# A change to a kernel

A Trainium2 kernel in raw Bass. Each change is traced through the code before it is run; then its result is given, and at the end why.

## The inputs

The reference program's inputs, by name, type and shape:

~~~text
L0_attn_x: float32 [8, 256, 128]
L0_attn_Wq: float32 [1024, 128]
L0_attn_Wk: float32 [1024, 128]
L0_attn_Wv: float32 [2048, 128]
L0_attn_Wb: float32 [16, 128]
L0_attn_Wa: float32 [16, 128]
L0_attn_A_log: float32 [16]
L0_attn_dt_bias: float32 [16]
L0_attn_Wo: float32 [128, 2048]
L0_attn_conv_q: float32 [1024, 4]
L0_attn_conv_k: float32 [1024, 4]
L0_attn_conv_v: float32 [2048, 4]
L0_ffn_weight: float32 [128, 128]
L1_attn_wq: float32 [128, 128]
L1_attn_wk: float32 [32, 128]
L1_attn_wv: float32 [32, 128]
L1_attn_wo: float32 [128, 128]
L1_ffn_Wr: float32 [8, 128]
L1_ffn_Wg: float32 [8, 512, 128]
L1_ffn_Wu: float32 [8, 512, 128]
L1_ffn_Wd: float32 [8, 128, 512]
~~~

## The kernel

This version passes the check below. Parts that the changes do not touch are left out, as marked.

~~~python
# ... lines 1 to 7 stand in the diff
ALU = mybir.AluOpType
ACT = mybir.ActivationFunctionType
AX = mybir.AxisListType
NB, T, D = 8, 256, 128
H, DK, DV = 16, 64, 128
NE, DFF = 8, 512
NP = NB // 2
NT = 16
GH = 2
NG = H // GH
NJ = GH * 4
NN = NP * NG
RK = 10
LAG = 9
# ... lines 22 to 28 left out
def program(nc, x_d, wqkv_d, conv_d, wab_d, gate_d, wo_d, sgn_d, lay2_d, wex_d,
            ident_d, bmask_d, emask_d, lmask_d, sel_d, reset_d, out_d):
    with ExitStack() as ctx:
        def sb(name, shape, dt=F32):
            return ctx.enter_context(nc.sbuf_tensor(name, shape, dt))
        def sem(name):
            return ctx.enter_context(nc.semaphore(name))
        D2 = [ctx.enter_context(nc.psum_tensor(f"pair{i}", [128, 1024], F32)) for i in range(2)]
        bank = [D2[i // 2][:, 512 * (i % 2):512 * (i % 2) + 512] for i in range(4)]
        bank += [ctx.enter_context(nc.psum_tensor(f"bank{i}", [128, 512], F32)) for i in range(4, 8)]
        X = sb("X", [128, NT, 128])
        ident = sb("ident", [128, 128])
        identb = sb("identb", [128, 128], BF16)
        emask = sb("emask", [128, 256])
        emaskb = sb("emaskb", [128, 2, 128], BF16)
# ... lines 44 to 46 left out
        cst = sb("cst", [128, 1])
        nh = sb("nh", [128, 8])
        conv = sb("conv", [128, 32, 4])
        WQ = sb("WQ", [128, 6144])
# ... lines 51 to 66 stand in the diff
        YP = sb("YP", [128, NJ, 64])
        XP = sb("XP", [128, NJ, 64])
# ... lines 69 to 75 left out
        ones = sb("ones", [128, 32])
        spare = sb("spare", [128, 2])
# ... lines 78 to 83 stand in the diff
        QN = sb("QN", [128, 2, 4, H])
        Vt = sb("V", [128, 4, GH, 4, 128])
        U = sb("U", [128, GH, 4, 128])
# ... lines 87 to 90 left out
        et = sb("et", [128, 2, 512])
        qb = sb("qb", [128, 2, 512])
        xT = sb("xnT", [128, 3, 512])
        xn = sb("xn", [128, 4, 128])
# ... lines 95 to 100 stand in the diff
        lay2 = kyf[:, 0:LAY2]
        awq, awk, awv, awo, wr = (kyf[:, o:o + k] for o, k in ((0, 128), (128, 32), (160, 32), (192, 128), (320, 8)))
# ... lines 103 to 106 left out
        QT = [a.bitcast(BF16).rearrange("p (x m t) -> p x m t", x=2, m=4) for a in (SM[:, 3072:5120], SM[:, 0:2048], WQ[:, 4096:6144])]
# ... lines 108 to 143 left out
        POS = [PPf[:, 280 + 16 * i:296 + 16 * i].bitcast(U32).rearrange("p (k t) -> p k t", k=2) for i in range(2)]
        IW = [PPf[:, 312 + NS * i:312 + NS * i + NS].bitcast(U32) for i in range(2)]
# ... lines 146 to 152 stand in the diff
            sem(f"s_n{n}") for n in ("st", "ag", "var", "rs", "xn", "tr", "xT"))
        s_kproj, s_kcopy, s_ktap, s_kconv, s_kfin, s_ksq, s_ksel = (
            sem(f"s_k{n}") for n in ("proj", "copy", "tap", "conv", "fin", "sq", "sel"))
# ... lines 156 to 164 stand in the diff
        s_u1p, s_u1, s_v2p, s_v2, s_u2p, s_u2 = (sem(f"s_{n}") for n in ("u1p", "u1", "v2p", "v2", "u2p", "u2"))
        s_o, s_osq, s_ot, s_ms, s_mt, s_r1, s_r2, s_wo, s_x = (
            sem(f"s_{n}") for n in ("o", "osq", "ot", "ms", "mt", "r1", "r2", "wo", "x"))
        s_sgn, s_sgp, s_sgx = sem("s_sgn"), sem("s_sgp"), sem("s_sgx")
        s_one = sem("s_one")
        s_pp, s_p1, s_py, s_p2, s_p3, s_vz = (sem(f"s_{n}") for n in ("pp", "p1", "py", "p2", "p3", "vz"))
        s_un, s_em = [sem("s_un0"), sem("s_un1")], [sem("s_em0"), sem("s_em1")]
        s_tp, s_cm, s_ct, s_cq, l_mx, s_sm, s_dc, s_eo, s_xa = (
            sem(n) for n in ("s_tp", "s_cm", "s_ct", "s_cq", "l_mx", "s_sm", "s_dc", "s_eo", "s_xa"))
        RD, RD4 = 34, 17
        s_rp, s_lg, s_rd, s_re, s_rk, s_rkd, s_ix2 = (sem(f"s_{n}") for n in ("rp", "lg", "rd", "re", "rk", "rkd", "ix2"))
        l_sc, l_xs, l_w, l_ys, l_g = (sem("l_sc0"), sem("l_sc1")), [sem(f"l_xs{k}") for k in range(NX)], [sem(f"l_w{k}") for k in range(6)], [
            sem(f"l_ys{k}") for k in range(3)], [sem(f"l_g{k}") for k in range(4)]
        s_et, s_xt, s_g, s_u, s_rg, s_h, s_y, s_ye, s_xo = (sem(f"s_{n}") for n in ("et", "xt", "g", "u", "rg", "h", "y", "ye", "xo"))
        def ct_of(t):
            return (1 - t % 2) * 8 + (t // 2) % 8
        def squares_of(t):
            return (et, vc)[t // 2 % 2][:, t % 2, :] if t < NK0 else kc[:, t % 2, :]
        def ky_of(t):
            return (ky, vy)[t // 2 % 2 if t < NK0 else 0][:, t % 2]
        def kc_of(t):
# ... lines 186 to 191 stand in the diff
            return bank[1 if hh and n < NN - 3 else 6]
        def wbank(n, hh):
# ... lines 194 to 196 left out
        def mask(lv, q):
            return lmask[q, lv:lv + 1, :].to_broadcast([q.stop - q.start, NJ, 64])
# ... lines 199 to 202 left out
        ALL = slice(0, 128)
# ... lines 204 to 206 left out
                  (("at", 0, 1), ("sg", 2, 2), ("at", 1, 1), ("at", 2, 2), ("sg", 3, 0), ("at", 3, 1), ("ex", 0, 0), ("ex", 1, 0),
                   ("ex", 2, 2), ("ex", 3, 1))]
# ... lines 209 to 216 stand in the diff
            if p < NP - 1:
                GAP[NG * p + 21] = ("norm", ("sg", p))
                GAP[NG * p + 22] = ("signed", p)
        GAP[35] = ("norm", ("at", 0))
        GAP[NN + LAG - 1] = ("norm", ("at", 1))
        def gap(s, kind):
            k, v = GAP[s] if s in GAP else (None, None)
# ... lines 224 to 258 left out
        for q, b, per in ((1, 2, 6), (2, 11, 3), (3, 27, 3)):
# ... lines 260 to 334 left out
        def emptied(item):
# ... lines 336 to 344 left out
            if kind == "signed":
                return s_sgx, NP
            return {"router": s_lg, "rank": s_rkd, "T": s_xt, "Y": s_ye, "G": s_rg, "U": s_h}[kind], item[1] + 1
        def free(item):
            k = bank_of(item)
            i = TURNS[k].index(item)
            if i:
# ... lines 352 to 358 stand in the diff
        @block.sync
        def _(e):
            e.dma_start(X[:, :, :], x_d.rearrange("b (c p) d -> p (b c) d", p=128)).then_inc(l_x, 16)
            e.dma_start(ident[:, :], ident_d).then_inc(l_id, 16)
# ... lines 363 to 369 left out
            e.dma_start(lmask[:, :, :], lmask_d[:, 4:6, :]).then_inc(l_mask, 16)
# ... lines 371 to 395 stand in the diff
                    e.dma_start(FB[64 * hh:64 * hh + 64, sl, :],
                                fscr[p % 2, GH * g + hh:GH * g + hh + 1, :].to_broadcast([64, 512])).then_inc(s_fb[sl], 16)
            def blocks(n):
                e.wait_ge(s_am, 6 * n + 6)
# ... lines 400 to 412 left out
            def clear():
                e.wait_ge(s_set, NS_SET - 1)
                z = idle[:, 0:256].bitcast(F32)
                for S in range(2):
                    e.dma_start(xs_d[S].rearrange("(i p) c -> p i c", p=128), z.unsqueeze(1).to_broadcast([128, NS, 128])).then_inc(l_zero, 16)
            def replicate(q, k):
# ... lines 419 to 428 stand in the diff
                        e.wait_ge(s_wo, 2 * NN)
# ... lines 430 to 438 left out
            def item(kind, *a):
# ... lines 440 to 447 left out
                elif kind == "load":
# ... lines 449 to 452 left out
                    else:
                        e.wait_ge(l_rep[3], 16 * len(REP))
                        e.wait_ge(s_p3, 2 * NP)
# ... lines 456 to 470 left out
                elif kind == "out":
# ... lines 472 to 494 stand in the diff
                if n >= NN - 3:
# ... lines 496 to 501 left out
        def _(e):
            def norm(key, b, sm, value):
# ... lines 504 to 507 left out
                if i:
                    e.wait_ge(s_nxT, i)
# ... lines 510 to 513 left out
            def gap_wait(s):
# ... lines 515 to 518 left out
                if key is not None:
                    e.wait_ge(s_nxT, NI[key] + 1)
                p = gap(s, "signed")
                if p is not None:
# ... lines 523 to 537 stand in the diff
                if t % 16 == 0:
                    e.wait_ge(s_nxT, NI["l0", p] + 1)
                if t >= NK0:
                    if t % 2:
                        e.wait_ge(s_vtap, 2 * g + 2)
                    else:
                        e.wait_ge(s_am, 6 * g + 5)
                elif t >= 2:
                    e.wait_ge(s_ktap, t - 1)
# ... lines 547 to 549 left out
            def ksel(t):
# ... lines 551 to 556 left out
                ins.then_inc(s_ksel, 1)
            def gates(p):
                if p:
                    e.wait_ge(s_vV, 2 * (NG * p + 2 - LAG) - 1)
# ... lines 561 to 563 left out
            def vproj(v):
# ... lines 565 to 571 stand in the diff
                    else:
                        e.wait_ge(s_ktap, NK0)
                        gap_wait(LAG)
                e.matmul(vbank(v)[:, :], wqkv[:, ct * 128:(ct + 1) * 128], xT[:, (n // NG) % 3, :],
                         start=True, stop=True).then_inc(s_vproj, 1)
            def vtr(v):
                n, hh = v // 2, v % 2
                if hh:
                    e.wait_ge(s_vV, v)
                    if n + 1 < NN:
                        gap_wait(n + 1 + LAG)
                else:
                    e.wait_ge(s_vtap, v + 1)
                e.wait_ge(s_vfin, v + 1)
                for k in range(4):
                    ins = e.transpose(bank[0][:, k * 128:(k + 1) * 128], vc[:, hh, k * 128:(k + 1) * 128], ident[:, :])
# ... lines 588 to 620 stand in the diff
                    e.wait_ge(s_kfin, 2 * n + 2)
                    e.wait_ge(s_kt, n + 1)
                    e.wait_ge(s_ktap, min(2 * (n + LAG) + 2, 2 * NN))
# ... lines 624 to 627 left out
                if n or i:
                    e.wait_ge(s_am, 6 * n + 2 * i)
# ... lines 630 to 636 left out
                ins.then_inc(s_gk, 1)
# ... lines 638 to 745 left out
            def signed_mm(p, b, sm, value):
# ... lines 747 to 749 left out
                e.wait_ge(s_nxT, NI["sg", p] + 1)
# ... lines 751 to 757 left out
            for t in range(NK0):
# ... lines 759 to 767 left out
                if t == 2:
                    e.wait_ge(s_set, NS_SET - 1)
                    for o in (0, 32, 64):
                        e.matmul(bank[7][o:o + 32, :], identb[:, 0:32], idle[:, :], start=True, stop=True)
                    e.matmul(bank[4][:, :], identb[:, :], idle[:, :], start=True, stop=True)
                if t >= 2:
# ... lines 774 to 781 stand in the diff
                e.wait_ge(*free((kind, q)))
                if kind == "Q":
                    e.wait_ge(l_aw, 16)
                    e.wait_ge(s_nxT, NI["at", q] + 1)
# ... lines 786 to 792 left out
            def unit(ch, q, r):
                f, d, t0 = r % 6, D2[ch], 256 * ch
                if r == 0 and q == 0:
                    e.wait_ge(s_am, 6 * NN)
                    if ch == 0:
                        e.wait_ge(s_vV, 2 * NN)
                        e.wait_ge(s_x, 8 * (NN - 3))
                    else:
                        e.wait_ge(s_exp, 3 * NN)
                        e.wait_ge(s_vtap, 2 * NN)
# ... lines 803 to 840 left out
            def values(kind, ch, q, c):
# ... lines 842 to 851 left out
                for t in range(c + 1):
                    for m in range(4):
                        for g in range(4):
                            a = 3 * (g // 2) + EXPU.index((c, t))
                            ins = e.matmul(bank[5][32 * g:32 * g + 32, o:o + 128],
# ... lines 857 to 859 left out
                                           skip_group_check=True)
# ... lines 861 to 874 left out
            def rank(S):
# ... lines 876 to 879 left out
                for t in range(8):
                    ins = e.matmul(b[:, t + 1:9, :], every, Ab[:, t:t + 1, :].to_broadcast([128, 8 - t, 8]), start=False, stop=t == 7,
                                   skip_group_check=True)
# ... lines 883 to 931 left out
            for s in range(LAG, NN + LAG + 3):
# ... lines 933 to 946 stand in the diff
                if gap(s, "lengths") is not None: lengths(gap(s, "lengths"))
                if gap(s, "gates") is not None: gates(s // NG)
                if gap(s, "norm") is not None: norm(gap(s, "norm"), bank[0], s_vV, 2 * g - 1)
                if gap(s, "signed") is not None: signed_mm(gap(s, "signed"), bank[0], s_vV, 2 * g - 1)
# ... lines 951 to 957 stand in the diff
                elif j < 0: fill(2)
                more(s, 4)
                if has_g: vproj(2 * g)
                if has_j: inv_d(j)
                elif j < 0: fill(2)
                if has_g: vproj(2 * g + 1)
                if has_k and s % NG == NG - 1: ksel(2 * s)
# ... lines 965 to 996 left out
        def _(e):
# ... lines 998 to 1019 left out
            def ksq(t):
                e.wait_ge(s_kfin, t + 1)
                if 4 <= t < NK0:
                    e.wait_ge(s_ksel, t - 3)
                e.activation(squares_of(t).rearrange("p (b t) -> p b t", b=2), KQ[:, (t // 2) % RK, :, t % 2, :], ACT.Square).then_inc(s_ksq, 1)
            def vcopy(v):
# ... lines 1026 to 1028 left out
                else:
                    e.wait_ge(s_kfin, NK0)
                e.activation(vy[:, v % 2, :, 3:259], vbank(v)[:, :].rearrange("p (b t) -> p b t", b=2), ACT.Copy).then_inc(s_vcopy, 1)
                if v >= 2:
                    e.wait_ge(s_vtr, v - 1)
                else:
                    e.wait_ge(s_ksel, NK0)
                e.activation(vc[:, v % 2, :], vbank(v)[:, :], ACT.Copy, scale=conv[:, 16 + v % 16, 3:4]).then_inc(s_vtap, 1)
# ... lines 1037 to 1041 left out
            def vV(v):
# ... lines 1043 to 1046 left out
                e.activation(Vt[:, n % 4, hh, :, :], bank[0][:, :].rearrange("p (t n) -> p t n", t=4), ACT.Copy).then_inc(s_vV, 1)
            def gates1(p):
                a = 6 * p
                e.wait_ge(s_gd, 7 * p + 2)
                e.activation(gE, gB, ACT.Abs).then_inc(s_ga, 1)
                e.activation(gl, gx, ACT.Abs).then_inc(s_ga, 1)
                e.wait_ge(s_ga, a + 1)
                e.activation(gE, gE, ACT.Exp, scale=-1.0).then_inc(s_ga, 1)
                e.wait_ge(s_ga, a + 2)
                e.activation(gl, gl, ACT.Exp, scale=-1.0).then_inc(s_ga, 1)
# ... lines 1057 to 1063 stand in the diff
                e.wait_ge(s_gn, p + 1)
# ... lines 1065 to 1087 stand in the diff
                    e.wait_ge(s_u2p, n)
                e.activation(YF[0:64, :, 0:64], YP[0:64], ACT.Copy).then_inc(s_yfc, 1)
                e.activation(YF[64:128, :, 64:128], YP[64:128], ACT.Copy).then_inc(s_yfc, 1)
            def inv_n(n):
                e.wait_ge(s_ic, n + 1)
                e.activation(PP[64:128], wide(bank[4])[64:128], ACT.Copy, scale=-1.0).then_inc(s_in, 1)
            def inv_o(n):
# ... lines 1095 to 1097 left out
                e.activation(YF[0:64, :, 64:128], wide(bank[5])[0:64], ACT.Copy).then_inc(s_yfo, 1)
            def u1(n):
# ... lines 1100 to 1102 left out
                e.activation(U[:, :, 0:4:2, :], bank[6][:, :].rearrange("p (h b n) -> p h b n", h=GH, b=2), ACT.Copy).then_inc(s_u1, 1)
            def u2(n):
                e.wait_ge(s_u2p, n + 1)
                e.activation(U[:, :, 1:4:2, :], bank[6][:, :].rearrange("p (h b n) -> p h b n", h=GH, b=2), ACT.Copy).then_inc(s_u2, 1)
            def ot(n, hh):
# ... lines 1108 to 1111 left out
                e.activation(OT(n)[:, hh, :], obank(n, hh)[:, :], ACT.Copy).then_inc(s_ot, 1)
# ... lines 1113 to 1115 left out
            for t in range(NK0):
                kcopy(t)
                if t == 2:
                    e.wait_ge(l_gate, 16)
                    e.activation(gate[:, 4:5], gate[:, 0:1], ACT.Exp).then_inc(s_gexp, 1)
                if t == NK0 - 1:
                    lengths2(0)
                if t:
# ... lines 1124 to 1131 stand in the diff
                if t == 13:
                    norm(("l0", 1))
                if t == NK0 - 2:
                    lengths1(0)
            ksilu(NK0 - 1)
            ksq(NK0 - 2)
            ksq(NK0 - 1)
# ... lines 1139 to 1145 stand in the diff
                    e.wait_ge(s_pp, 3 * q + 1)
                    if q:
                        e.wait_ge(l_rep[q - 1], 16 * len(REP))
                    else:
                        e.wait_ge(s_ksel, 2 * NN)
                    e.activation(Q1, bank[bank_of((kind, q))][:, :], ACT.Copy).then_inc(s_p1, 1)
                elif kind == "QQ":
                    q, = a
                    e.wait_ge(s_py, 2 * q + 1)
                    e.activation(Q2, Qy, ACT.Copy).then_inc(s_p2, 1)
                elif kind == "K":
                    q, = a
                    e.wait_ge(s_pp, 3 * q + 2)
                    if q == 0:
                        e.wait_ge(s_gk, 3 * 25)
                    elif q == 1:
                        e.wait_ge(s_vconv, 6 * NN)
                    e.activation(K1[q], bank[bank_of((kind, q))][0:32, :], ACT.Copy).then_inc(s_p1, 1)
                elif kind == "KK":
                    q, = a
                    e.wait_ge(s_py, 2 * q + 2)
                    e.activation(K2, Ky[q], ACT.Copy).then_inc(s_p2, 1)
# ... lines 1168 to 1196 left out
                elif kind == "T":
# ... lines 1198 to 1201 left out
                    e.activation(XST[i % 2], bank[7][:, 0:128], ACT.Copy).then_inc(s_xt, 1)
# ... lines 1203 to 1208 left out
                elif kind == "Y":
# ... lines 1210 to 1213 left out
                    e.activation(YB[i % 3], bank[7][:, 0:128], ACT.Copy).then_inc(s_ye, 1)
# ... lines 1215 to 1218 left out
            for s in range(LAG, NN + LAG + 3):
                g, i, j, w = s - LAG, s - LAG - 1, s - LAG - 2, s - LAG - 3
                has_k, has_g, has_i, has_j, has_w = LAG < s < NN, 0 <= g < NN, 0 <= i < NN, 0 <= j < NN, w >= 0
                has_p = LAG <= s < NN - 1
                has_l, p = s % NG == 0 and LAG < s <= NN, s // NG - 1
                has_e = s % NG == NG - 1 and LAG < s < NN
                if has_g: exp(g, 0)
                if 0 <= j - 1 < NN - 3: ot(j - 1, 0)
                if g == NN: vV(2 * g - 1)
                if has_l: lengths2(p)
                if has_g: exp(g, 1)
# ... lines 1230 to 1236 stand in the diff
                if has_k: ksilu(2 * s)
# ... lines 1238 to 1273 left out
        def _(e):
# ... lines 1275 to 1319 left out
            def kconv(t, taps=range(3)):
                if 0 in taps:
                    e.wait_ge(s_kcopy, t + 1)
                    e.wait_ge(s_ktap, t + 1)
                for k in taps:
                    tap(k2(t), ky_of(t), ct_of(t), s_kconv, t, k)
            def vconv(v):
                e.wait_ge(s_vcopy, v + 1)
                e.wait_ge(s_vtap, v + 1)
                for k in range(3):
# ... lines 1330 to 1337 stand in the diff
            def gates2(p, k):
                d = 7 * p
                if k == 0:
                    e.wait_ge(s_ga, 6 * p + 6)
# ... lines 1342 to 1345 left out
                elif k == 2:
                    e.scalar_tensor_tensor(gE, gB, 0.0, gE, ALU.min, ALU.subtract).then_inc(s_gd, 1)
# ... lines 1348 to 1350 left out
                else:
                    e.wait_ge(s_gd, d + 6)
                    e.tensor_scalar(gc[32:48, :], gE, 0.6931471805599453, None, ALU.add).then_inc(s_gd, 1)
# ... lines 1354 to 1375 stand in the diff
                AM = AMt[:, n % 3]
                if i == 0 and n >= 3:
                    e.wait_ge(s_o, 2 * (n - 3) + 2)
# ... lines 1379 to 1385 stand in the diff
                else:
                    ins = e.tensor_tensor(AM[:, hh, :, 256:512].rearrange("p b (k t) -> p b k t", k=2),
                                          G[:, :].rearrange("p (b k t) -> p b k t", b=2, k=2),
                                          E.rearrange("p (b t) -> p b t", b=2).unsqueeze(2).to_broadcast([128, 2, 2, 128]), ALU.mult)
                ins.then_inc(s_am, 1)
# ... lines 1391 to 1407 left out
            def inv_y(n, lv):
# ... lines 1409 to 1411 left out
                e.tensor_tensor(y, y, odd(bank[5][:, :]), ALU.subtract).then_inc(s_iy, 1)
# ... lines 1413 to 1423 left out
            def rms(n):
# ... lines 1425 to 1429 left out
                e.scalar_tensor_tensor(RR[:, 0, :, :], ST[:, :, 0].rearrange("p (h t) -> p t h", h=GH), 1.0 / 128,
                                       QN[:, n // NG % 2, :, GH * (n % NG):GH * (n % NG) + GH], ALU.mult, ALU.add).then_inc(s_r1, 1)
# ... lines 1432 to 1446 left out
            e.memset(cst[:, 0:1], 1.0).then_inc(s_set, 1)
# ... lines 1448 to 1454 left out
            e.tensor_copy(identb[:, :], ident[:, :]).then_inc(s_set, 1)
            norm2(("l0", 0))
            e.memset(idle[:, :], 0.0).then_inc(s_set, 1)
            e.memset(ones[:, :], 1.0).then_inc(s_set, 1)
# ... lines 1459 to 1474 stand in the diff
                    gates1(0)
# ... lines 1476 to 1479 left out
                if t == 10:
                    e.wait_ge(s_set, NS_SET)
                    e.wait_ge(l_mask, 64)
                    for k in range(5):
# ... lines 1484 to 1489 stand in the diff
                my = MY[ch].rearrange("p (a m) -> p a m", m=4)
# ... lines 1491 to 1494 left out
                e.scalar_tensor_tensor(my, mx, -1.0, part(0), ALU.mult, ALU.subtract).then_inc(s_tp, 1)
# ... lines 1496 to 1498 left out
                e.tensor_tensor(part(2), my, part(1), ALU.subtract).then_inc(s_cm, 1)
            def route(S, k):
# ... lines 1501 to 1519 left out
                elif k == 2:
                    e.wait_ge(s_rd, then(e.tensor_tensor(EQ, EQ, first.unsqueeze(1).to_broadcast([128, 8, 8]), ALU.mult)))
# ... lines 1522 to 1630 left out
            for s in range(LAG, NN + LAG + 3):
                g, i, j, w = s - LAG, s - LAG - 1, s - LAG - 2, s - LAG - 3
                has_k, has_g, has_i, has_j, has_w = LAG < s < NN, 0 <= g < NN, 0 <= i < NN, 0 <= j < NN, w >= 0
                has_p = LAG <= s < NN - 1
                has_l, p = s % NG == 0 and LAG < s <= NN, s // NG - 1
                has_e = s % NG == NG - 1 and LAG < s < NN
                has_n = s % NG == NG - 1 and s + 1 < NN
                if has_k: kconv(2 * s)
                for it in PREP0.get(s - 1, []):
                    if it[0] != "V": item(*it)
                if has_l: lengths2(p)
                if has_j: inv_p(j, 1)
                if has_g: am(g, 0)
# ... lines 1644 to 1656 stand in the diff
                if has_k: kconv(2 * s + 1, [1])
                if has_j: inv_y(j, 1)
                more(s, 3)
                if has_k: kconv(2 * s + 1, [2])
                if has_g: am(g, 4)
                if has_g: am(g, 5)
# ... lines 1663 to 1685 left out
        def _(e):
# ... lines 1687 to 1695 left out
            norm(("l0", 0))
# ... lines 1697 to 1708 stand in the diff
                if n:
                    e.wait_ge(s_su, c)
                e.memset(diag, -1.0).then_inc(s_su, 1)
                for k in range(14, 0, -1):
                    c += 1
                    e.wait_ge(s_su, c)
                    e.tensor_tensor(tmp[:, :, 0:k, 0:15 - k], sub[:, :, 0:k, k:k + 1].to_broadcast([128, 2, k, 15 - k]),
                                    sub[:, :, k:k + 1, k + 1:16].to_broadcast([128, 2, k, 15 - k]), ALU.mult).then_inc(s_su, 1)
                    c += 1
                    e.wait_ge(s_su, c)
                    e.tensor_tensor(sub[:, :, 0:k, k + 1:16], sub[:, :, 0:k, k + 1:16], tmp[:, :, 0:k, 0:15 - k],
                                    ALU.subtract).then_inc(s_su, 1)
            def scaled(n):
                e.wait_ge(s_fb[n % 2], 32 * (n // 2) + 32)
                e.wait_ge(s_kfin, 2 * n + 2)
                if n >= 2:
# ... lines 1725 to 1730 stand in the diff
                    e.wait_ge(s_p2, 2 * q + 1)
                    if q:
                        e.wait_ge(l_rep[q - 1], 16 * len(REP))
                    e.tensor_tensor(Q3, Qy, Q2, ALU.subtract).then_inc(s_p3, 1)
                elif kind == "KK":
# ... lines 1736 to 1739 left out
                    e.tensor_tensor(K3, Ky[q], K2, ALU.subtract).then_inc(s_p3, 1)
# ... lines 1741 to 1750 left out
                elif kind == "res":
# ... lines 1752 to 1757 left out
                    for k in range(2):
                        e.indirect_dma_start(GB[t % 4][k], None, ys_d[S], bass.IndirectOffsetOnAxis(ap=POS[S][:, k, t % 8:t % 8 + 1], axis=0)).then_inc(
# ... lines 1760 to 1765 stand in the diff
                if w >= 0:
# ... lines 1767 to 1770 left out
                if s == 34:
                    e.wait_ge(s_gd, 7 * NP)
                    e.wait_ge(s_gk, 3 * 24)
# ... lines 1774 to 1777 left out
                if g == NN:
                    e.wait_ge(s_gk, 3 * NN)
                    e.wait_ge(s_vconv, 6 * NN)
                    e.wait_ge(s_vtap, 2 * NN)
                    e.memset(SM[:, 2048:3072].bitcast(BF16), 1.0)
# ... lines 1783 to 1786 left out
                        ins = e.memset(ONESM[:, m, 8 * m:8 * m + 8], 1.0)
# ... lines 1788 to 1793 stand in the diff
                        for it in tick(t):
# ... lines 1795 to 1873 left out
~~~

## The check

Each version is built for the chip and then run in the instruction-level simulator with its race detector on. The run must end, and the outputs must be finite and agree with the reference within bounds. A version can fail by a data race, a semaphore race, a deadlock, NaN or inf, wrong values, a read of memory that it has not written, or a refusal by the build. The simulator fills memory that was never written with NaN and refuses most reads of bytes that still belong to an earlier tile. The race detector takes semaphore waits and drains, with what follows from them, as order. Queue order serves between TensorE's matmuls and transposes, except in the row-tile case below; on another engine it does not order a compute instruction's write after an earlier compute instruction's read, whatever the distance. It also counts as data races, when nothing orders them, two engines on one PSUM bank and 32-partition quadrant, reads included; two matmuls from different row tiles of one tiling mode into one bank and quadrant; and two Pool instructions in which different Q7 cores both read or both write the same 16 partitions, the cores being counted from each operand's start partition. A wait on an engine's compute instruction covers its earlier compute instructions. Most reads of SBUF or PSUM bytes last written under another tensor's name are refused, padding included.

## Change 1, to the kernel above

~~~diff
--- before.py
+++ after.py
@@ -1,7 +1,6 @@
 import concourse.bass as bass
 from concourse import mybir
 from contextlib import ExitStack
-import struct
 F32 = mybir.dt.float32
 BF16 = mybir.dt.bfloat16
 U32 = mybir.dt.uint32
@@ -51,16 +50,14 @@
         wqkv = WQ[:, 0:4096]
         wo = WQ[:, 4096:6144].rearrange("p (h d) -> p h d", h=H)
         SM = sb("SM", [128, 6406])
-        gB, gE = SM[32:48, 0:512], SM[32:48, 512:1024]
+        gB, gE = SM[96:112, 3072:3584], SM[96:112, 3584:4096]
         gx, gl, gc, gn, reset = (SM[0:80, o:o + 512] for o in (3072, 3584, 4096, 4608, 5120))
-        spl = SM[0:80, 5632:6400].bitcast(BF16).rearrange("p (k t) -> p k t", k=3)
         gate = SM[0:80, 6400:6406]
-        fr = SM[32:48, 0:512]
-        nq = SM[64:80, 0:512]
+        fr = SM[96:112, 4096:4608]
+        nq = SM[96:112, 4608:5120]
+        CB = SM[:, 6144:6272].rearrange("p (x t h) -> p x t h", x=2, t=4)
         FB = SM[:, 2048:3072].rearrange("p (s t) -> p s t", s=2)
         KT2 = SM[:, 1024:2048].rearrange("p (s b t) -> p s b t", s=2, b=2)
-        CRt = [SM[o:o + 6, 0:512].bitcast(BF16).rearrange("p (h t) -> p h t", h=GH) for o in (0, 96)]
-        DRt = [SM[o:o + 6, 512:1024].bitcast(BF16).rearrange("p (h t) -> p h t", h=GH) for o in (0, 96)]
         KQ = sb("KQ", [128, RK, 2, 2, 256])
         AMt = sb("AM", [128, 3, GH, 2, 768])
         YF = sb("YF", [128, NJ, 128])
@@ -78,6 +75,7 @@
         ST = sb("ST", [128, 8, 32])
         scratch = nc.dram_tensor("scratch", (4, 12, 32, 32), F32, kind="Internal").ap()
         fscr = nc.dram_tensor("fscr", (2, H, 512), F32, kind="Internal").ap()
+        dscr = nc.dram_tensor("dscr", (2, H, 512), F32, kind="Internal").ap()
         xs_d = [nc.dram_tensor(f"xs{i}", (NS * 128, 128), F32, kind="Internal").ap() for i in range(2)]
         ys_d = [nc.dram_tensor(f"ys{i}", (NS * 128, 128), F32, kind="Internal").ap() for i in range(2)]
         PP = sb("PP", [128, NJ, 64])
@@ -95,6 +93,7 @@
         st = sb("st", [128, 2, 40])
         RR = sb("RR", [128, 2, 4, GH])
         sgn = sb("sgn", [128, 128])
+        ER = [SM[:, 0:512], SM[:, 512:1024], SM[:, 5632:6144], et[:, 0, :], et[:, 1, :]]
         KQf, AMf, Vf = flat(KQ[:, :, :, :, :]), flat(AMt[:, :, :, :, :]), flat(Vt[:, :, :, :, :])
         YFf, kyf, vyf, etf, qbf = flat(YF[:, :, :]), flat(ky[:, :, :, :]), flat(vy[:, :, :, :]), flat(et[:, :, :]), flat(qb[:, :, :])
         Uf, kcf, vcf = flat(U[:, :, :, :]), flat(kc[:, :, :]), flat(vc[:, :, :])
@@ -146,7 +145,6 @@
         (l_x, l_id, l_wq, l_cv, l_wab, l_gate, l_mask, l_wo) = (
             sem(f"l_{n}") for n in ("x", "id", "wq", "cv", "wab", "gate", "mask", "wo"))
         l_aw, l_zero, l_rep = sem("l_aw"), sem("l_zero"), [sem(f"l_rep{q}") for q in range(NP)]
-        s_rows = [sem("s_rows0"), sem("s_rows1")]
         s_out = sem("s_out")
         s_set, s_zero, s_gexp = sem("s_set"), sem("s_zero"), sem("s_gexp")
         s_nst, s_nag, s_nvar, s_nrs, s_nxn, s_ntr, s_nxT = (
@@ -156,9 +154,9 @@
         s_vproj, s_vcopy, s_vtap, s_vconv, s_vfin, s_vtr, s_vV = (
             sem(f"s_v{n}") for n in ("proj", "copy", "tap", "conv", "fin", "tr", "V"))
         s_gab, s_gd, s_ga, s_gn, s_gl, s_gs = (sem(f"s_g{n}") for n in ("ab", "d", "a", "n", "l", "s"))
-        s_ge, s_gk, s_exp, s_am = (sem(f"s_{n}") for n in ("ge", "gk", "exp", "am"))
+        s_mk, s_gk, s_exp, s_am = (sem(f"s_{n}") for n in ("mk", "gk", "exp", "am"))
         s_fr, s_fw, s_kt, s_nq, s_qp, s_qn = (sem(f"s_{n}") for n in ("fr", "fw", "kt", "nq", "qp", "qn"))
-        s_fb = [sem("s_fb0"), sem("s_fb1")]
+        s_fb, s_fd = [sem("s_fb0"), sem("s_fb1")], [sem(f"s_fd{i}") for i in range(3)]
         s_bi, s_su, s_tt, s_i0, s_iy, s_ix, s_ia, s_ip, s_ib, s_ic, s_in, s_id, s_yfd, s_yfo, s_yfc = (
             sem(f"s_{n}") for n in ("bi", "su", "tt", "i0", "iy", "ix", "ia", "ip", "ib", "ic", "in", "id", "yfd", "yfo", "yfc"))
         s_bo = [sem(f"s_bo{a}") for a in range(4)]
@@ -186,6 +184,8 @@
             return (kc, qb)[t // 2 % 2 if t < NK0 else 0][:, t % 2, :]
         def kbank(t):
             return bank[t % 2 if t < NK0 else 3 - t % 2]
+        def lengths_bank(p):
+            return bank[0 if p else 5]
         def vbank(v):
             return bank[2 * (v % 2)]
         def obank(n, hh):
@@ -209,8 +209,8 @@
         NI = {(a, i): k for k, (a, i, _, _, _) in enumerate(NORMS)}
         GAP = {}
         for p in range(NP):
-            GAP[NG * p + LAG] = ("lengths", p)
             if p:
+                GAP[NG * p + NG] = ("lengths", p)
                 GAP[NG * p + 2] = ("gates", p)
             if 1 <= p < NP - 1:
                 GAP[NG * p + 7] = ("norm", ("l0", p + 1))
@@ -352,7 +352,6 @@
                 return emptied(TURNS[k][i - 1])
             return {0: (s_em[0], 12 * NP), 4: (s_x, 8 * NN), 6: (s_r1, NN), 7: (s_nq, NP)}[k]
         NS_SET = 8
-        ONES = struct.unpack("f", struct.pack("I", 0x3F803F80))[0]
         NSU = 29
         NK0 = 2 * LAG + 2
         block = ctx.enter_context(nc.Block())
@@ -371,25 +370,39 @@
             e.dma_start(reset, reset_d).then_inc(l_mask, 16)
             e.dma_start(wo, wo_d).then_inc(l_wo, 16)
             e.dma_start(sgn[:, :], sgn_d).then_inc(l_wo, 16)
-            e.wait_ge(s_zero, 5)
-            def rows(n):
-                p, g, sl = n // NG, n % NG, n % 2
-                src, dst = slice(g * GH, g * GH + GH), slice(64 + g * GH, 64 + g * GH + GH)
-                e.wait_ge(s_gs, 3 * p + 3)
-                if n >= 2:
-                    e.wait_ge(s_ge, 3 * (n - 2) + 3)
-                for r in range(3):
-                    e.dma_start(CRt[sl][r:r + 1, :, :], spl[src, r, :]).then_inc(s_rows[sl], 16)
-                    e.dma_start(DRt[sl][3 + r:4 + r, :, :], spl[dst, r, :]).then_inc(s_rows[sl], 16)
+            e.wait_ge(s_zero, 3)
             def factors(p):
-                e.wait_ge(s_fr, p + 1)
+                e.wait_ge(s_gs, p + 1)
                 if p >= 2:
                     e.wait_ge(s_kt, NG * (p - 1))
+                    e.wait_ge(s_mk, 3 * NG * (p - 1))
+                e.dma_start(dscr[p % 2], gn[64:80, :]).then_inc(s_fw, 16)
+                e.wait_ge(s_fr, p + 1)
                 e.dma_start(fscr[p % 2], fr).then_inc(s_fw, 16)
+            def exponents(n):
+                p, h = n // NG, GH * (n % NG)
+                if n % NG == 0:
+                    e.wait_ge(s_fw, 32 * p + 32)
+                d = dscr[p % 2, h:h + GH, :]
+                for i in range(3):
+                    q = 3 * n + i
+                    if q >= 5:
+                        e.wait_ge(s_am, 2 * (q - 4))
+                    elif q >= 3:
+                        e.wait_ge(s_ksel, NK0)
+                    if n:
+                        e.wait_ge(s_mk, 3 * (n - 1) + i + 1)
+                    if i < 2:
+                        rows = d[:, 256 * i:256 * i + 256]
+                    else:
+                        rows = d.rearrange("h (b t) -> (h b) t", b=2)[:, 128:256]
+                    w = 256 if i < 2 else 128
+                    e.dma_start(ER[q % 5].rearrange("p (x t) -> p x t", t=w),
+                                rows.unsqueeze(0).to_broadcast([128, 512 // w, w])).then_inc(s_fd[i], 16)
             def spread(n):
                 p, g, sl = n // NG, n % NG, n % 2
                 if g == 0:
-                    e.wait_ge(s_fw, 16 * p + 16)
+                    e.wait_ge(s_fw, 32 * p + 32)
                 if n >= 2:
                     e.wait_ge(s_kt, n - 1)
                 for hh in range(GH):
@@ -419,10 +432,11 @@
                 side, jj, gp = REP[k]
                 if k == 0:
                     if q == 0:
-                        e.wait_ge(s_gs, 3 * NP)
+                        e.wait_ge(s_fw, 32 * NP)
+                        e.wait_ge(s_qp, 2 * NP)
                         e.wait_ge(s_one, 1)
                     elif q == 1:
-                        e.wait_ge(s_ge, 3 * NN)
+                        e.wait_ge(s_am, 6 * NN)
                         e.wait_ge(s_gk, 3 * NN)
                         e.wait_ge(s_one, 3)
                     elif q == 2:
@@ -472,23 +486,14 @@
                     t, = a
                     e.wait_ge(s_xo, 2 * t + 2)
                     e.dma_start(out_d[t // 2, (t % 2) * 128:(t % 2) * 128 + 128, :], X[:, t, :]).then_inc(s_out, 16)
-            def rows_first():
-                for r in range(3):
-                    if r < 2:
-                        e.wait_ge(s_gl, 2 + r)
-                    else:
-                        e.wait_ge(s_gs, 3)
-                    e.dma_start(CRt[0][r:r + 1, :, :], spl[0:GH, r, :]).then_inc(s_rows[0], 16)
-                    e.dma_start(DRt[0][3 + r:4 + r, :, :], spl[64:64 + GH, r, :]).then_inc(s_rows[0], 16)
             factors(0)
-            rows_first()
+            exponents(0)
             spread(0)
-            rows(1)
             spread(1)
             for n in range(NN):
                 if n and n + 1 < NN: spread(n + 1)
+                if n + 1 < NN: exponents(n + 1)
                 blocks(n)
-                if 0 < n < NN - 1: rows(n + 1)
                 if n % NG == NG - 2 and n + 2 < NN: factors((n + 2) // NG)
                 if n == 2: clear()
                 if n == 24: weights()
@@ -523,15 +528,21 @@
                     e.wait_ge(s_sgx, p + 1)
                 p = gap(s, "lengths")
                 if p is not None:
-                    e.wait_ge(s_qn, p + 1)
+                    e.wait_ge(s_qn, 2 * p + 2)
             def lengths(p):
                 e.wait_ge(s_nq, p + 1)
+                e.wait_ge(s_gs, p + 1)
                 if p:
-                    e.wait_ge(s_vV, 2 * NG * p - 1)
+                    e.wait_ge(s_vV, 2 * (NG * p + NG - LAG) - 1)
                 else:
-                    e.wait_ge(s_ktap, NK0)
+                    e.wait_ge(s_nxT, 2)
+                b = lengths_bank(p)
                 for k in range(4):
-                    ins = e.matmul(bank[0][:, k * 16:k * 16 + 16], nq[:, k * 128:(k + 1) * 128], ident[64:80, 64:80], start=True, stop=True)
+                    ins = e.matmul(b[:, k * 16:k * 16 + 16], nq[:, k * 128:(k + 1) * 128], ident[96:112, 96:112], start=True, stop=True)
+                ins.then_inc(s_qp, 1)
+                e.wait_ge(s_qp, 2 * p + 1)
+                for k in range(4):
+                    ins = e.matmul(b[:, 64 + k * 16:64 + k * 16 + 16], gn[0:16, k * 128:(k + 1) * 128], ident[0:16, 0:16], start=True, stop=True)
                 ins.then_inc(s_qp, 1)
             def kproj(t):
                 p, g = t // 16, t // 2 - LAG - 1
@@ -565,7 +576,9 @@
                 n, hh = v // 2, v % 2
                 ct = 16 + v % 16
                 if hh:
-                    e.wait_ge(s_exp, 3 * n + 3)
+                    e.wait_ge(s_ktap, min(2 * (n + LAG) + 2, 2 * NN))
+                    if n:
+                        e.wait_ge(s_vtap, v - 1)
                 else:
                     if n:
                         e.wait_ge(s_vV, v)
@@ -588,33 +601,6 @@
                 ins.then_inc(s_vtr, 1)
             def spans(i):
                 return [(i, 0, 0, 512)] if i < 2 else [(0, 128, 0, 256), (1, 128, 256, 256)]
-            def decay(n, i):
-                q, sl = 3 * n + i, n % 2
-                CR, DR = CRt[sl], DRt[sl]
-                if i == 0:
-                    e.wait_ge(s_rows[sl], 96 * (n // 2 + 1))
-                if q:
-                    e.wait_ge(s_exp, q)
-                if i == 0 and n:
-                    e.wait_ge(s_vtap, 2 * n)
-                    e.wait_ge(s_ktap, min(2 * (n + LAG) + 2, 2 * NN))
-                if i < 2:
-                    e3 = bank[2][:, :].rearrange("p (h t) -> p h t", h=GH)
-                    for hh in range(GH):
-                        e.matmul(e3[:, hh, :], CR[0:6, hh, i * 256:i * 256 + 128], DR[0:6, hh, i * 256:i * 256 + 256],
-                                 start=hh == 0, stop=False, skip_group_check=True)
-                    ins = e.matmul(e3[:, :, 0:128], identb[:, :], emaskb[:, 1:2, :].to_broadcast([128, GH, 128]), start=False, stop=True,
-                                   skip_group_check=True)
-                else:
-                    e4 = bank[2][:, :].rearrange("p (h b t) -> p h b t", h=GH, b=2)
-                    for hh in range(GH):
-                        for b in range(2):
-                            o = b * 256 + 128
-                            e.matmul(e4[:, hh, b, :], CR[0:6, hh, o:o + 128], DR[0:6, hh, o:o + 128],
-                                     start=hh + b == 0, stop=False, skip_group_check=True)
-                    ins = e.matmul(e4, identb[:, :], emaskb[:, 1:2, :].unsqueeze(1).to_broadcast([128, GH, 2, 128]), start=False, stop=True,
-                                   skip_group_check=True)
-                ins.then_inc(s_ge, 1)
             def gram(n, i):
                 m = n % RK
                 if i == 0:
@@ -774,8 +760,9 @@
                     fill(2)
             for t in range(NK0 - 4, NK0):
                 ksel(t)
+            lengths(0)
             e.wait_ge(l_wo, 32)
-            e.wait_ge(s_zero, 5)
+            e.wait_ge(s_zero, 3)
             def prep(kind, q):
                 b = bank[bank_of((kind, q))]
                 x = NORMS[NI["at", q]][4]
@@ -933,14 +920,12 @@
                 g, i, j, w = s - LAG, s - LAG - 1, s - LAG - 2, s - LAG - 3
                 has_k, has_g, has_i, has_j, has_w = LAG < s < NN, 0 <= g < NN, 0 <= i < NN, 0 <= j < NN, w >= 0
                 has_p = LAG <= s < NN - 1
-                if has_g: decay(g, 0)
                 if g == NN: vtr(2 * g - 1)
                 more(s, 0)
                 if has_j: inv_a(j, 1)
                 elif j < 0: fill(2)
                 more(s, 1)
                 if has_g: gram(g, 0)
-                if has_g: decay(g, 1)
                 if has_w: squares(w)
                 more(s, 2)
                 if has_g: gram(g, 1)
@@ -951,7 +936,6 @@
                 if has_j: inv_b(j, 1)
                 elif j < 0: fill(4)
                 more(s, 3)
-                if has_g: decay(g, 2)
                 if has_g: gram(g, 2)
                 if 0 < g < NN: vtr(2 * g - 1)
                 if has_j: inv_c(j)
@@ -1057,7 +1041,7 @@
             def gates2(p):
                 a = 6 * p
                 e.wait_ge(s_ga, a + 3)
-                e.activation(gE, gE, ACT.Ln, bias=cst[32:48, 0:1]).then_inc(s_ga, 1)
+                e.activation(gE, gE, ACT.Ln, bias=cst[96:112, 0:1]).then_inc(s_ga, 1)
                 e.wait_ge(s_ga, a + 4)
                 e.activation(gl, gl, ACT.Ln, bias=cst[0:80, 0:1]).then_inc(s_ga, 1)
             def lengths1(p):
@@ -1065,23 +1049,24 @@
                 e.activation(gn, gn, ACT.Ln).then_inc(s_gl, 1)
             def lengths2(p):
                 if p:
-                    e.wait_ge(s_rows[0], 96 * 4 * p)
-                    e.wait_ge(s_rows[1], 96 * 4 * p)
-                    e.wait_ge(s_fw, 16 * p)
-                e.wait_ge(s_gs, 3 * p + 1)
+                    e.wait_ge(s_fw, 32 * p)
+                e.wait_ge(s_gs, p + 1)
                 e.activation(fr, gn[32:48, :], ACT.Exp).then_inc(s_fr, 1)
-                e.activation(spl[:, 0, :], gn, ACT.Copy).then_inc(s_gl, 1)
-            def lengths3(p):
-                e.wait_ge(s_gs, 3 * p + 2)
-                e.activation(spl[:, 1, :], gn, ACT.Copy).then_inc(s_gl, 1)
             def exp(n, i):
-                q = 3 * n + i
-                e.wait_ge(s_ge, q + 1)
-                if q >= 2:
-                    e.wait_ge(s_am, 2 * q - 2)
-                else:
-                    e.wait_ge(s_ksel, NK0)
-                e.activation(et[:, q % 2, :], bank[2][:, :], ACT.Exp).then_inc(s_exp, 1)
+                p, h = n // NG, GH * (n % NG)
+                E = ER[(3 * n + i) % 5]
+                if i == 0:
+                    e.wait_ge(s_qn, 2 * p + 2)
+                e.wait_ge(s_mk, 3 * n + i + 1)
+                for hh in range(GH):
+                    if i < 2:
+                        a = E[:, 256 * hh:256 * hh + 256]
+                        ins = e.activation(a, a, ACT.Exp, bias=CB[:, p % 2, 2 * i, h + hh:h + hh + 1])
+                    else:
+                        for b in range(2):
+                            a = E[:, 256 * hh + 128 * b:256 * hh + 128 * b + 128]
+                            ins = e.activation(a, a, ACT.Exp, bias=CB[:, p % 2, 2 * b + 1, h + hh:h + hh + 1])
+                ins.then_inc(s_exp, 1)
             def inv_yf(n):
                 e.wait_ge(s_iy, 2 * n + 2)
                 if n:
@@ -1124,8 +1109,6 @@
                     ksilu(t - 1)
                 if t >= 2:
                     ksq(t - 2)
-                if t == NK0 - 1:
-                    lengths3(0)
                 if t == 5:
                     gates1(0)
                     gates2(0)
@@ -1139,7 +1122,7 @@
             exp_ahead()
             e.wait_ge(l_wo, 32)
             e.activation(sgn[:, :], sgn[:, :], ACT.Sign).then_inc(s_sgn, 1)
-            e.wait_ge(s_zero, 5)
+            e.wait_ge(s_zero, 3)
             def item(kind, *a):
                 if kind == "Q":
                     q, = a
@@ -1230,7 +1213,6 @@
                 more(s, 0)
                 more(s, 1)
                 if gap(s, "norm") is not None: norm(gap(s, "norm"))
-                if has_l: lengths3(p)
                 more(s, 2)
                 if has_g: exp(g, 2)
                 more(s, 3)
@@ -1330,8 +1312,6 @@
                     tap(v2(v), vy[:, v % 2], 16 + v % 16, s_vconv, v, k)
             def gates1(p):
                 e.wait_ge(s_gab, 2 * p + 2)
-                if p:
-                    e.wait_ge(s_fw, 16 * p)
                 b = bank[0 if p else 2]
                 e.tensor_scalar(gx, b[0:80, :], gate[:, 1:2], None, ALU.add).then_inc(s_gd, 1)
                 e.tensor_copy(gB, b[96:112, :]).then_inc(s_gd, 1)
@@ -1354,22 +1334,19 @@
             def lengths1(p):
                 e.wait_ge(s_ksel, 16 * p + 16)
                 if p:
-                    e.wait_ge(s_qp, p)
+                    e.wait_ge(s_qp, 2 * p)
+                    e.wait_ge(s_fw, 32 * p)
                 e.tensor_scalar(nq, bank[7][64:80, :], 1e-12, 1e-6, ALU.max, ALU.mult).then_inc(s_nq, 1)
                 e.tensor_scalar(gn, bank[7][0:80, :], 1e-12, None, ALU.max).then_inc(s_gn, 1)
             def lengths(p):
-                e.wait_ge(s_qp, p + 1)
-                e.tensor_copy(QN[:, p % 2], bank[0][:, 0:64].rearrange("p (t h) -> p t h", t=4)).then_inc(s_qn, 1)
+                e.wait_ge(s_qp, 2 * p + 2)
+                b = lengths_bank(p)
+                e.tensor_copy(QN[:, p % 2], b[:, 0:64].rearrange("p (t h) -> p t h", t=4)).then_inc(s_qn, 1)
+                e.tensor_copy(CB[:, p % 2], b[:, 64:128].rearrange("p (t h) -> p t h", t=4)).then_inc(s_qn, 1)
             def lengths2(p):
-                e.wait_ge(s_gl, 3 * p + 1)
+                e.wait_ge(s_gl, p + 1)
                 e.wait_ge(s_gd, 7 * p + 7)
                 e.scalar_tensor_tensor(gn, gn, gate[:, 3:4], gc, ALU.mult, ALU.add).then_inc(s_gs, 1)
-            def lengths3(p):
-                e.wait_ge(s_gl, 3 * p + 2)
-                e.tensor_tensor(gn, gn, spl[:, 0, :], ALU.subtract).then_inc(s_gs, 1)
-            def lengths4(p):
-                e.wait_ge(s_gl, 3 * p + 3)
-                e.tensor_tensor(spl[:, 2, :], gn, spl[:, 1, :], ALU.subtract).then_inc(s_gs, 1)
             def am(n, i):
                 part, hh = i // 2, i % 2
                 q = 3 * n + part
@@ -1379,7 +1356,7 @@
                 e.wait_ge(s_exp, q + 1)
                 e.wait_ge(s_gk, q + 1)
                 G = bank[(3, 1)[hh]]
-                E = et[:, q % 2, 256 * hh:256 * hh + 256]
+                E = ER[q % 5][:, 256 * hh:256 * hh + 256]
                 if part < 2:
                     ins = e.tensor_tensor(AM[:, hh, part, :].rearrange("p (c n) -> p c n", c=3)[:, 0:3:2, :],
                                           G[:, :].rearrange("p (k t) -> p k t", k=2), E.unsqueeze(1).to_broadcast([128, 2, 256]), ALU.mult)
@@ -1459,16 +1436,9 @@
             e.wait_ge(l_cv, 16)
             e.wait_ge(s_set, NS_SET - 1)
             for t in range(NK0):
-                if t < NK0 - 1:
-                    kconv(t)
-                else:
-                    kconv(t, [0])
-                    lengths3(0)
-                    kconv(t, [1, 2])
+                kconv(t)
                 if t == NK0 - 2:
                     lengths2(0)
-                if t == NK0 - 1:
-                    lengths4(0)
                 if t == 3:
                     e.wait_ge(s_gexp, 1)
                     e.tensor_scalar(gate[:, 5:6], gate[:, 4:5], gate[:, 2:3], None, ALU.mult).then_inc(s_set, 1)
@@ -1484,6 +1454,7 @@
                         gates2(0, k)
                 if t == NK0 - 3:
                     lengths1(0)
+            lengths(0)
             def top(ch, q, x):
                 part = lambda k: MXP[ch][x].rearrange("p c (g k m) -> p (c g) k m", g=2, k=3)[:, :, k, :]
                 mx = MX[ch][:, x].rearrange("p c g m -> p (c g) m")
@@ -1644,13 +1615,11 @@
                 if has_g: am(g, 1)
                 more(s, 0)
                 more(s, 1)
-                if has_l: lengths3(p)
                 if has_k: kconv(2 * s + 1, [0])
                 if has_w: rms(w)
                 more(s, 2)
                 if has_g: am(g, 2)
                 if has_g: am(g, 3)
-                if has_l: lengths4(p)
                 if gap(s, "gates") is not None: gates1(s // NG)
                 if gap(s, "lengths") is not None: lengths(gap(s, "lengths"))
                 if gap(s, "signed") is not None: signed(gap(s, "signed"), bank[0])
@@ -1697,12 +1666,9 @@
             e.wait_ge(s_set, NS_SET - 1)
             e.wait_ge(l_mask, 64)
             e.tensor_copy(emaskb[:, :, :], emask[:, :].rearrange("p (k t) -> p k t", k=2)).then_inc(s_zero, 1)
-            e.memset(SM[0:6, 0:1024], ONES).then_inc(s_zero, 1)
             e.memset(YF[:, :, :], 0.0).then_inc(s_zero, 1)
             e.memset(SU[:, :], 0.0).then_inc(s_zero, 1)
-            e.wait_ge(s_zero, 4)
-            e.memset(SM[96:102, 0:1024], ONES).then_inc(s_zero, 1)
-            e.wait_ge(s_zero, 5)
+            e.wait_ge(s_zero, 3)
             def substitute(n):
                 c = NSU * n
                 e.wait_ge(s_bi, 64 * n + 64)
@@ -1725,6 +1691,12 @@
                     e.wait_ge(s_gk, 3 * (n - 2) + 3)
                 e.tensor_tensor(KT2[:, n % 2], KQ[:, n % RK, :, 0, :], FB[:, n % 2, :].rearrange("p (b t) -> p b t", b=2),
                                 ALU.mult).then_inc(s_kt, 1)
+            def causal(n):
+                for i in range(3):
+                    x, w = (2, 256) if i < 2 else (4, 128)
+                    a = ER[(3 * n + i) % 5].rearrange("p (x t) -> p x t", t=w)[:, :, 0:128]
+                    e.wait_ge(s_fd[i], 16 * n + 16)
+                    e.affine_select(a, a, [[0, x], [1, 128]], ALU.is_ge, -1e30, 0, -1).then_inc(s_mk, 1)
             def item(kind, *a):
                 if kind == "QQ":
                     q, = a
@@ -1760,6 +1732,7 @@
                             l_g[t % 4], 16)
             norm(("l0", 1))
             scaled(0)
+            causal(0)
             for s in range(LAG, NN + LAG + 3):
                 g, w = s - LAG, s - LAG - 3
                 if g + 1 < NN: scaled(g + 1)
@@ -1788,6 +1761,7 @@
                     ins.then_inc(s_one, 1)
                 if gap(s + 1, "norm") is not None:
                     norm(gap(s + 1, "norm"))
+                if g + 1 < NN: causal(g + 1)
                 if g < NN: substitute(g)
                 for k in range(10):
                     for t in MORE.get((s, k), []):
~~~

### Trace

1. Hunks in order.
- Imports, `ONES`: removed.
- SM layout: `gB`, `gE`, `fr`, `nq` move to partitions 96:112, columns 3072:5120; `spl`, `CRt`, `DRt` go; `CB` = columns 6144:6272.
- DRAM `dscr` (2, H, 512); `ER` = SM columns 0:512, 512:1024, 5632:6144, `et[:,0]`, `et[:,1]`.
- Semaphores: `s_rows`, `s_ge` go; `s_mk`, `s_fd[0..2]` come.
- `lengths_bank`: bank 5 for p = 0, else bank 0. `GAP` lengths moves to step 8p+8, p ≥ 1.
- Sync: `rows` goes; `factors` also stores `gn[64:80]` (`s_fw` 32 per p); new `exponents`; `replicate` waits change.
- TensorE: `lengths` gets a second matmul group (`s_qp` 2 per p); `vproj` waits change; `decay` goes; `lengths(0)` follows the prologue.
- ScalarE: `lengths2` shrinks, `lengths3` goes, `exp` works in place on `ER` with bias `CB`.
- VectorE: `gates1` loses a wait, `lengths1` gains one, `lengths` copies `CB` (`s_qn` 2 per p), `am` reads `ER`.
- Pool: two memsets go (`s_zero` 5 to 3); new `causal`.

2. Counts. NP = 4, NG = 8, NN = 32, NK0 = 20. Per p: `s_gl` 1, `s_gs` 1, `s_fr` 1, `s_qp` 2, `s_qn` 2, `s_fw` 32. The waits `p + 1`, `2 * p + 2`, `32 * p` match. `s_zero` keeps three printed increments. Waits on `s_fw` are multiples of 32, and `factors(p)` at n = 8p−2 follows `exponents(8(p-1))`, which waited `32 * (p-1) + 32` on the same queue, so no early increment fills a count.

3. Overlap in SM? Partitions 96:112 are disjoint from `gx`..`gn` on 0:80. `ER[2]` 5632:6144 starts where `reset` ends (5120+512); `CB` ends at 6272, below `gate` at 6400. `KT2` and `FB` fill 1024:3072. No new SBUF tensor. The printed `gates2` line of `k == 2` reads `gB`, `gE`, both at 96; some other gate lines are left out.

4. Ring of `ER`. Trip n = 0: q = 0, 1, 2 into slots 0, 1, 2, no earlier user. n = 1: q = 3, 4 into `et`, after `s_ksel ≥ NK0`, which ends the prologue squares; q = 5 into slot 0 waits `s_am ≥ 2`, the two `am` reading q = 0. Last: q = 95, slot 0, waits 182 = 2·90+2, the readers of q = 90. `s_fd[i]` has one DMA in flight through `s_mk ≥ 3(n-1)+i+1`. The chain `s_fd`, `s_mk`, `s_exp`, `s_am` orders DMA, mask, exp and read.

5. Cycle? `exponents(n+1)` waits at most `s_am ≥ 2(3n+5-4) = 6n+2`, met in group n, and stands before `blocks(n)`. `causal(g+1)` precedes `substitute(g)` and needs only those DMAs. `exp(8p, 0)` at step 8p+9 needs `s_qn ≥ 2p+2` from step 8p+8. `factors(p)` at n = 8p−2 needs `s_gs ≥ p+1` from the head of step 8p+8; Sync has issued `blocks(8p-2)` and `exponents(8p-1)` before it. No loop forms.

6. GAP keys: 16, 24, 32 against gates 10, 18, 26, norms 15, 23, 21, 29, 37, signed 22, 30, 38, and 35, 40. No collision. Bank 0 at step s = 8p+8, g = 8p−1: `lengths` waits `s_vV ≥ 2g−1`, the value `gates` uses; the next `vtr(2g−1)` calls `gap_wait(n+1+LAG)` = `gap_wait(s)` and waits `s_qn ≥ 2p+2`.

7. Two row tiles into one bank: `nq` at row 96, `gn[0:16]` at row 0. `e.wait_ge(s_qp, 2 * p + 1)` stands between the groups. The first group of the next p follows `s_nq`, which follows `s_qp ≥ 2p`. Closed. All matmuls are single `start=True, stop=True`; the Trainium skill, PSUM — Partial Sum Buffer, states the first-matmul flag clears bits, not data.

8. `gn` lifetime. New readers: the `dscr` DMA and the `lengths` matmul. Next writer, VectorE `lengths1(p+1)`, waits `s_qp ≥ 2p+2` and `s_fw ≥ 32p+32`. ScalarE's read into `fr` is covered because the `fscr` DMA waits `s_fr`. `dscr[p % 2]` reuse waits `s_mk ≥ 24(p−1)`, all masks of p−2. `fr` no longer aliases `gB`, so the wait dropped from `gates1` is unneeded.

9. `CB[:, p % 2]` overwrite, p = 2, step 24: last readers are `exp(7, ·)` at step 16; `am(7, 5)` waited on `s_exp`. Does VectorE's own earlier wait order the copy? It precedes the copy on that queue, so yes.

10. Bank 5 in the prologue. TensorE `lengths(0)` waits `s_nxT ≥ 2`; which prologue code used bank 5 is left out. VectorE reads it before step 9. The next printed users are `inv_y(0)` and `inv_o(0)` at step 11, behind the `am(0)`, `blocks(0)` chain, itself behind `s_qn ≥ 2`. The target of `fill` is left out; the warm-up lines name banks 7 and 4.

11. Bank 2 after `decay` goes. It is `kbank` for odd t ≥ 20 and `vbank` for odd v. Removed waits: `s_rows`, `s_exp`, `s_vtap ≥ 2n`, `s_ktap`. `vproj(2n+1)` now waits `s_ktap ≥ 2(n+9)+2`: n = 1 gives 22, covering t = 21 of the previous step; n = 0 gives 20; late n clamp to 64. `s_vtap ≥ v−1 = 2n` covers `vcopy(2n−1)`. `kproj` for odd t at step s has g = s−9 and waits `s_vtap ≥ 2g+2`, the same step's odd `vcopy`. Both directions hold.

12. Tail. `replicate(1)` writes after `s_am ≥ 6·NN`, the last `ER` read; `replicate(0)` after `s_fw ≥ 128`, `s_qp ≥ 8`. `QT[0]` in bf16 covers SM columns 3072:5120 only, clear of `ER[2]` and `CB`. The memset of 2048:3072 touches neither.

13. Pool neighbours. `scaled` then `causal`, and `causal` then `substitute`, touch different bytes; each `affine_select` starts at partition 0 in and out, so every core keeps its 16 partitions. The removed `SM[96:102]` memset was the offset case. Whether the builder accepts this `affine_select` form, the Trainium skill does not say.

14. Values. Old exponent: c[p] + d[t] plus mask, c from rows 0:16, d from rows 64:80. New: d broadcast from `dscr`, c transposed into `CB[:, , k, h]`. For i < 2, token tile 2i matches columns `i*256 : +128`; for i = 2, tile 2b+1 matches `b*256+128`. `(h b)` merges since 512 = 2·256, layout (hh, b, t) matches `256*hh + 128*b`. The mask keeps t − p ≥ 0 in the first 128 columns and fills −1e30, exp giving 0. The content of `emask` is left out; columns 128:256 being unmasked agrees with keeping t ≥ p.

15. No printed line yields a fault. The riskiest new access is TensorE's two-row-tile write to `lengths_bank(p)`, closed by `e.wait_ge(s_qp, 2 * p + 1)`; bank 5's unprinted prologue use remains open. The forecast is a pass.

Verdict before the run: it passes the check (chance of passing: 66 in 100).

### Result

The version passed the check. It also gave the right result on a Trainium2 chip.

## Why change 1 passed

A near version failed with a data race:

~~~text
PsumBankConflict: PSUM bank conflict (core 0): PE WRITE(bank5) and the earlier PE WRITE(bank5) both use PSUM bank 5, partitions 0-31, and nothing orders them: the earlier instruction is PE instruction #104 and engine PE is only synchronized with PE instructions through #92. PSUM collision: two Tensor Engine matmuls from different row tiles (stationary operands at SBUF partitions 96 and 0, tiling mode 32x128) write the same PSUM bank quadrant (partitions 0-127 and 0-127) without ordering. The PE array runs different row tiles of one tiling mode concurrently; on trn2 this is NRT error 1004 (PSUM_COLLISION) at 4 or more fp32 columns per matmul and silently wrong sums at 1-2 columns.
[cut]
~~~

From that version to this one:

~~~diff
--- before.py
+++ after.py
@@ -434,5 +434,5 @@
                     if q == 0:
                         e.wait_ge(s_fw, 32 * NP)
-                        e.wait_ge(s_qp, NP)
+                        e.wait_ge(s_qp, 2 * NP)
                         e.wait_ge(s_one, 1)
                     elif q == 1:
@@ -539,5 +539,7 @@
                 b = lengths_bank(p)
                 for k in range(4):
-                    e.matmul(b[:, k * 16:k * 16 + 16], nq[:, k * 128:(k + 1) * 128], ident[96:112, 96:112], start=True, stop=True)
+                    ins = e.matmul(b[:, k * 16:k * 16 + 16], nq[:, k * 128:(k + 1) * 128], ident[96:112, 96:112], start=True, stop=True)
+                ins.then_inc(s_qp, 1)
+                e.wait_ge(s_qp, 2 * p + 1)
                 for k in range(4):
                     ins = e.matmul(b[:, 64 + k * 16:64 + k * 16 + 16], gn[0:16, k * 128:(k + 1) * 128], ident[0:16, 0:16], start=True, stop=True)
@@ -1333,10 +1335,10 @@
                 e.wait_ge(s_ksel, 16 * p + 16)
                 if p:
-                    e.wait_ge(s_qp, p)
+                    e.wait_ge(s_qp, 2 * p)
                     e.wait_ge(s_fw, 32 * p)
                 e.tensor_scalar(nq, bank[7][64:80, :], 1e-12, 1e-6, ALU.max, ALU.mult).then_inc(s_nq, 1)
                 e.tensor_scalar(gn, bank[7][0:80, :], 1e-12, None, ALU.max).then_inc(s_gn, 1)
             def lengths(p):
-                e.wait_ge(s_qp, p + 1)
+                e.wait_ge(s_qp, 2 * p + 2)
                 b = lengths_bank(p)
                 e.tensor_copy(QN[:, p % 2], b[:, 0:64].rearrange("p (t h) -> p t h", t=4)).then_inc(s_qn, 1)
~~~

The most exposed place is the new TensorE `lengths`, which writes one PSUM bank from two row tiles. The first four matmuls take `nq[:, k * 128:(k + 1) * 128]`, with `nq = SM[96:112, 4608:5120]`, so they start at partition 96. The next four take `gn[0:16, ...]` at partition 0. Both write all 128 partitions of `lengths_bank(p)`, columns 0:64 and 64:128.

The rule comes from the Trainium skill, PSUM — Partial Sum Buffer: different row tiles must not use one bank at the same time, software has to order them, and different addresses in one bank and quadrant still collide. The message states the same rule.

The near version had nothing between the two groups. Its message names bank 5, which is `lengths_bank(0)`, and stationary operands at partitions 96 and 0, which are `nq` and `gn[0:16]`. It calls #104 the earlier instruction, with TensorE synchronized only through #92; #104 is likely one of the `nq` matmuls.

This version puts `ins.then_inc(s_qp, 1)` on the last `nq` matmul and `e.wait_ge(s_qp, 2 * p + 1)` before the `gn` group. Matmuls complete in program order, so that one increment covers all four. The kernel before the change had only one group in `lengths`, so there was no such pair.

The trace in hindsight. Step 7 decided it: it named the row tiles 96 and 0 and the wait `e.wait_ge(s_qp, 2 * p + 1)`, the line the near version lacked. Step 10 rested on left-out lines for the prologue use of bank 5 and the target of `fill`; the run with the race detector settles that no unordered access there was reported. Step 13's doubt about `affine_select` is settled: the build accepted it. Step 14 guessed the content of `emask`, and step 3 lacked some gate lines; the agreeing outputs settle both.

To carry over. When a change adds a second matmul group into a PSUM bank that another group already writes, compare the start partitions of their stationary operands. If they lie in different row tiles of one tiling mode and both groups write the same 32-partition quadrant, look for a semaphore wait (here on the first group's last matmul) or an explicit drain between them, since disjoint columns and queue order do not separate them.
